# A change to a kernel

A Trainium2 kernel in raw Bass. Each change is traced through the code before it is run; then its result is given, and at the end why.

## The inputs

The reference program's inputs, by name, type and shape:

~~~text
x: float32 [100000, 64]
src: int32 [50000]
dst: int32 [50000]
edge_attr_32: float32 [50000, 32]
L1_gnn_W1n: float32 [64, 128]
L1_gnn_b1n: float32 [128]
L1_gnn_W2n: float32 [128, 64]
L1_gnn_b2n: float32 [64]
L1_gnn_W1e: float32 [32, 64]
L1_gnn_b1e: float32 [64]
L1_gnn_W2e: float32 [64, 64]
L1_gnn_b2e: float32 [64]
L1_gnn_res_w: float32 [1]
L1_gnn_dp_scale: float32 [1]
L1_gnn_gamma: float32 [64]
L1_gnn_beta: float32 [64]
~~~

## The kernel

This version passes the check below. Parts that the changes do not touch are left out, as marked.

~~~python
from contextlib import ExitStack
import concourse.bass as bass
from concourse import mybir
F32 = mybir.dt.float32
F16 = mybir.dt.float16
I32 = mybir.dt.int32
ALU = mybir.AluOpType
ACT = mybir.ActivationFunctionType
AX_X = mybir.AxisListType.X
P = 128
C = 64
CE = 32
N = 100000
E0 = 50000
T = 392
E = T * P
NC = 784
NP = NC * P
PADKEY = NP - 1
G = 7
NG = T // G
GC = G * C
NLO = 256
NHI = NP // NLO
ZROW = E
TROWS = E + P
SKIP = float(1 << 20)
# ... lines 28 to 31 left out
DCH = 28
NDC = NC // DCH
RW = 4
DW = RW + C
GR = 4
NGR = T // GR
TG = 14
NTR = NGR // TG
# ... lines 40 to 46 left out
    def next(self):
        self.n += 1
        self.previous = len(self.names)
        self.names = {}
    def sem(self, name):
        if name not in self.names:
            pool, k = self.sets[self.n % 2], len(self.names)
            if k == len(pool):
                pool.append(self.ctx.enter_context(self.nc.semaphore(f"phase{self.n % 2}_{k}")))
            self.names[name] = pool[k]
        return self.names[name]
    def landed(self, name, total):
        if name not in self.kept:
            self.kept[name] = Landed(self.ctx.enter_context(self.nc.semaphore(name)))
        return self.kept[name].next(total)
    def clear_previous(self, sp):
        for s in self.sets[1 - self.n % 2][:self.previous]:
            sp.sem_clear(s)
class Landed:
    def __init__(self, sem):
        self.sem, self.at, self.end = sem, 0, 0
    def next(self, total):
        self.at, self.end = self.end, self.end + total
        return self
def wait_apart(eng, passed, *waits):
    for sem, value in waits:
        eng.wait_ge(sem, value)
    eng.sem_inc(passed, 1)
class Chain:
    def __init__(self, eng, sem, base=0):
        self.eng, self.sem, self.base, self.n = eng, sem, base, 0
    def do(self, ins):
        ins.then_inc(self.sem, 1)
        self.n += 1
    def wait(self):
        self.eng.wait_ge(self.sem, self.base + self.n)
def turns(eng, n, body, last_apart=False):
    body(0)
    with eng.Fori(1, n - last_apart) as i:
        body(i)
    if last_apart:
        body(n - 1)
def later(i):
    return not isinstance(i, int) or i > 0
def reused(i, b, n):
    return later(i) or b >= n
def bcast(ap, n):
    return ap.unsqueeze(2).to_broadcast([ap.shape[0], ap.shape[1], n])
def program(nc, x, src, dst, attr_t, w1n, b1n, w2n, b2n, w1e, b1e, w2e, b2e, res_w, dp_scale, gamma, beta, out):
    with ExitStack() as ctx:
        def sb(name, shape, dt=F32):
            return ctx.enter_context(nc.sbuf_tensor(name, shape, dt))
        def psum(name, shape):
            return ctx.enter_context(nc.psum_tensor(name, shape, F32))
        def dram(name, shape):
            return nc.dram_tensor(name, shape, F32).ap()
        ph = Phase(nc, ctx)
        lowrow = [nc.dram_tensor(f"lowrow{a}", [E], F16).ap() for a in range(2)]
        node_tab = dram("node_tab", [NP, 4])
        s_rec = dram("s_rec", [E, DW])
        xn = dram("xn", [E, C])
        fe_nat = dram("fe_nat", [E, C])
        d_rec = dram("d_rec", [E, DW])
# ... lines 110 to 117 stand in the diff
        ones = sb("ones", [P, P])
        strict16 = sb("strict16", [P, P], F16)
        steps16 = sb("steps16", [P, NHI], F16)
# ... lines 121 to 126 stand in the diff
        beta_b = sb("beta_b", [P, C])
        key = sb("key", [P, 2, T])
        rank = sb("rank", [P, 2, T])
        skey_col = sb("skey_col", [P, 2, T])
        rdeg = sb("rdeg", [P, 2, T])
        TS = T + 2 * G
# ... lines 133 to 136 left out
        end_idx = sb("end_idx", [P, 2, TS], I32)
        scat_idx = sb("scat_idx", [P, 2, TS], I32)
        acc = sb("acc", [P, T, C])
# ... lines 140 to 166 left out
        cursor = [0]
# ... lines 168 to 182 left out
        class Norm:
# ... lines 184 to 207 left out
            def root(self, act, k):
                act.wait_ge(self.s_var, k + 1)
                nc.scalar.activation(self.r, self.r, ACT.Sqrt).then_inc(self.s_root, 1)
            def shift(self, dve, k):
                dve.wait_ge(self.s_root, k + 1)
                nc.vector.scalar_tensor_tensor(self.b, self.m, -0.5, self.r, ALU.mult, ALU.mult
                                               ).then_inc(self.s_shift, 1)
            def apply(self, act, rows, to, func, k, cols=None):
                cols = range(self.n) if cols is None else cols
# ... lines 217 to 224 left out
            def done(self, eng, k):
                eng.wait_ge(self.s_out, k + 1)
        def keys():
            ph.next()
            s_in, s_conv, s_low, s_turn, s_col, s_row, s_iota = (
                ph.sem(n) for n in ("k_in", "k_conv", "k_low", "k_turn", "k_col", "k_row", "k_iota"))
            s_zero, s_clear, s_const, s_par = (ph.sem(n) for n in ("k_zero", "k_clear", "k_const", "k_par"))
# ... lines 232 to 239 left out
            with nc.Block() as block:
                @block.sync
                def _(sp):
                    ph.clear_previous(sp)
                    for a, arr in enumerate((src, dst)):
                        sp.dma_start(raw[:, a, :].rearrange("p (b e) -> p b e", b=NTB),
                                     arr.rearrange("(b p e) -> p b e", b=NTB, p=TB)).then_inc(s_in, 16)
                    sp.dma_start(res_col[:], res_w.unsqueeze(0).to_broadcast([P, 1])).then_inc(s_par, 16)
                    sp.dma_start(dp_col[:], dp_scale.unsqueeze(0).to_broadcast([P, 1])).then_inc(s_par, 16)
                    sp.dma_start(gamma_b[:], gamma.unsqueeze(0).to_broadcast([P, C])).then_inc(s_par, 16)
                    sp.dma_start(beta_b[:], beta.unsqueeze(0).to_broadcast([P, C])).then_inc(s_par, 16)
                    sp.wait_ge(s_zero, 1)
                    for t in table:
                        sp.dma_start(t[ZROW:ZROW + P, :], zeros[:, 0:C]).then_inc(s_clear, 16)
                    sp.wait_ge(s_conv, 3)
                    for a in range(2):
                        sp.dma_start(lowrow[a].rearrange("(b p e) -> p b e", b=NTB, p=TB),
                                     row16[:, a, :].rearrange("p (b e) -> p b e", b=NTB)).then_inc(s_row, 16)
                    sp.wait_ge(s_row, 32)
                    sp.wait_ge(s_clear, 32)
                    sp.wait_ge(s_par, 64)
                @block.gpsimd
                def _(pool):
# ... lines 263 to 268 stand in the diff
                    pool.wait_ge(s_const, 4)
                    for m, op, fill in ((ident, ALU.not_equal, 1.0), (strict, ALU.is_gt, 0.0)):
                        nc.gpsimd.affine_select(out=m[:], in_=m[:], compare_op=op, fill=fill, base=0,
                                                pattern=[[1, P]], channel_multiplier=-1).then_inc(s_const, 1)
# ... lines 273 to 279 stand in the diff
                    nc.vector.tensor_scalar(low, raw, NLO - 1, None, ALU.bitwise_and).then_inc(s_low, 1)
                    nc.vector.tensor_copy(rowf, raw).then_inc(s_conv, 1)
                    dve.wait_ge(s_low, 1)
# ... lines 283 to 305 left out
                def _(pe):
                    pe.wait_ge(s_conv, 3)
                    pe.wait_ge(s_const, 6)
                    for a in range(2):
                        for j, rows in enumerate((rowf, rowl)):
                            for b in range(NTB):
                                nc.tensor.transpose(bank[2 * a + j][:, b * TB:(b + 1) * TB],
                                                    rows[:, a, b * P:(b + 1) * P], ident[0:TB, 0:TB]
                                                    ).then_inc(s_turn, 1)
        def tables():
            ph.next()
            s_hot, s_used, s_dve, s_pe, s_out, s_clear = (
                ph.sem(n) for n in ("t_hot", "t_used", "t_dve", "t_pe", "t_out", "t_clear"))
            cursor[0] = 0
            cnt = take(2, NC)
            tot = [take(2, NHI) for _ in range(3)]
            tab = take(NC, 4)
            XR = 4
            xr = [take(G, C) for _ in range(XR)]
            s_xin = [ph.landed(f"t_xin{b}", 16 * G * (XT // G // XR)).sem for b in range(XR)]
            s_xst = [ph.sem(f"t_xst{b}") for b in range(XR)]
            xview = xn.rearrange("(g k p) d -> g p k d", k=G, p=P)
            def turn_of(body):
                def turn(i):
                    for b in range(2):
                        for a in range(2):
                            body(i, b, a, i * 4 + b * 2 + a)
                return turn
            with nc.Block() as block:
# ... lines 335 to 344 left out
                def _(pool):
                    for g in range(XT // G):
# ... lines 347 to 349 left out
                        for k in range(G):
                            t = g * G + k
                            nc.gpsimd.indirect_dma_start(
                                xr[b][:, k, :], None, x,
# ... lines 354 to 365 stand in the diff
                    def hot(i, b, a, n):
                        if reused(i, b, 1):
                            dve.wait_ge(s_used, n - 1)
# ... lines 369 to 374 left out
                        ins.then_inc(s_hot, 1)
# ... lines 376 to 398 left out
                    for a in range(2):
                        for k, ps in ((0, bank[a]), (1, bank[6 + a])):
                            cols = slice(k * NHI, (k + 1) * NHI)
# ... lines 402 to 428 left out
        def ranks():
# ... lines 430 to 441 left out
            b1, b2 = take(1), take(C)
            at = [take(GR * P, parts=2 * CE) for _ in range(2)]
            zb, hid = take(GR * P), take(GR * P)
            fe = [take(GR, 2, C) for _ in range(2)]
            s_rec_in = [take(G, DW) for _ in range(G)]
            pos, lastp, any_ = take(T), take(T), take(T)
            s_build, s_big, s_rest, s_sum, s_x, s_pick, s_own = (
                [ph.sem(f"r_{n}{a}") for a in range(2)] for n in ("build", "big", "rest", "sum", "x", "pick", "own"))
            s_row = [[ph.sem(f"r_row{a}{b}") for b in range(2)] for a in range(2)]
            s_clear, s_w, s_z, s_zb, s_hid, s_mm, s_ft = (
                ph.sem("e_" + n) for n in ("clear", "w", "z", "zb", "hid", "mm", "ft"))
            s_at, s_fst = ([ph.sem(f"e_{n}{b}") for b in range(2)] for n in ("at", "fst"))
# ... lines 454 to 460 stand in the diff
            def each(a, i, body):
                for b in range(TG):
                    body(a, i, b, i * TG + b)
            def loops(eng, a, body, last_apart=False):
                turns(eng, NTR, lambda i: each(a, i, body), last_apart)
            with nc.Block() as block:
                @block.sync
                def _(sp):
                    ph.clear_previous(sp)
                    sp.wait_ge(s_clear, 2)
# ... lines 471 to 475 left out
                    def load(a, i, b, g):
                        if reused(i, b, 2):
                            sp.wait_ge(s_build[a], g - 1)
                        elif a:
                            sp.wait_ge(s_build[0], NGR)
                        sp.dma_start(rows16[b % 2], lowrow[a].unsqueeze(0)[:, bass.ds(g * (GR * P), GR * P)]
                                     .to_broadcast([P, GR * P])).then_inc(s_row[a][b % 2], 16)
# ... lines 483 to 530 left out
                def _(act):
# ... lines 532 to 548 left out
                    def record(i, b):
# ... lines 550 to 553 left out
                        act.dma_start(s_rec_in[r][:, :, RW:DW], xview[s]).then_inc(s_xr[r], 16)
# ... lines 555 to 561 left out
                    with act.Fori(1, FROM) as i:
                        each(1, i, split)
                    act.wait_ge(s_ready, 1)
                    act.wait_ge(s_xst, 16)
# ... lines 566 to 571 stand in the diff
                        pe.wait_ge(s_build[a], g + 1)
                        later_group = reused(i, b, 1)
# ... lines 574 to 621 left out
                def _(dve):
                    def own(a, i, b, g):
# ... lines 624 to 629 stand in the diff
                        t = bass.ds(g * GR + k, 1)
                        nc.vector.tensor_scalar(low_hot[b % 2][:, k, :], steps16[:, 0:NLO], low_col[:, a, t], None, ALU.is_equal)
                        nc.vector.tensor_scalar(high_hot[b % 2][:, k, :], steps16[:], high_col[:, a, t], None, ALU.is_equal)
                        nc.vector.tensor_scalar(same[b % 2][k], rows16[b % 2][:, k * P:GR * P], low_col[:, a, t], None, ALU.is_equal
                                                ).then_inc(s_own[a], 1)
                    def close(a, i, b, g):
# ... lines 636 to 638 left out
                        dve.wait_ge(s_own[a], g * GR + GR)
# ... lines 640 to 642 left out
                    def remain(a, i, b, g):
                        dve.wait_ge(s_big[a], g + 1)
                        for h in range(2):
                            ins = nc.vector.tensor_tensor(rest[(b + 1) % 2][:, h, :], bank[2 * a + h][:, 0:NHI],
                                                          big[(b + 1) % 2][:, h, :], ALU.subtract)
                        ins.then_inc(s_rest[a], 1)
                    def pick(a, i, b, g, k):
                        n = g * GR + k
                        dve.wait_ge(s_x[a], n + 1)
                        nc.vector.scalar_tensor_tensor(junk[k], bank[4 + k][:, 0:NHI], 1.0, high_hot[b % 2][:, k, :], ALU.mult, ALU.mult,
                                                       accum_out=rank[:, a, bass.ds(n, 1)]).then_inc(s_pick[a], 1)
# ... lines 654 to 667 stand in the diff
                        if isinstance(i, int):
                            return (i * TG + b + 1) // TG, (b + 1) % TG, g + 1
                        return (i, b + 1, g + 1) if b < TG - 1 else (i + 1, 0, g + 1)
# ... lines 671 to 689 left out
                    def assemble(a, rec, put):
                        c = asm
                        base, deg = looked[:, a, :, 2 * a], looked[:, a, :, 2 * a + 1]
# ... lines 693 to 743 left out
        class Sums:
# ... lines 745 to 756 left out
            def load(self, sp, i, b, g):
                if reused(i, b, 2):
                    sp.wait_ge(*self.summed(g - 1))
                elif b == 0:
                    sp.wait_ge(self.s_zero, 2)
                sp.dma_start(self.join_row[b % 2], joins[self.a].unsqueeze(0)[:, bass.ds(g * (G * P), G * P)]
                             ).then_inc(self.s_join[b % 2], 16)
# ... lines 764 to 789 left out
            def summed(self, n):
                return self.s_in, n * G
# ... lines 792 to 797 left out
        NB = 4
        TURN = 8
        NT = NG // TURN
        DH = DCH // 2
        assert NT * TURN == NG and NDC == 4 * NT and DH == 2 * G
        class Order:
# ... lines 804 to 811 left out
            def fetch(self, act):
                act.dma_start(self.meta, self.rec[:, 0:RW].rearrange("(t p) f -> p t f", p=P)).then_inc(self.s_in, 16)
            def fields(self, dve):
# ... lines 815 to 817 left out
                dve.wait_ge(self.s_in, 16)
                above = rdeg[:, a, :]
                c.do(nc.vector.tensor_scalar(above, m[:, :, 0], SKIP, None, ALU.is_ge))
                c.wait()
                c.do(nc.vector.scalar_tensor_tensor(skey_col[:, a, :], above, -SKIP, m[:, :, 0], ALU.mult, ALU.add))
# ... lines 823 to 829 stand in the diff
                    c.do(nc.vector.tensor_copy(src_idx[:, 0:T], m[:, :, 2]))
                    c.do(nc.vector.memset(src_idx[:, T:TS], 0))
                    c.do(nc.vector.memset(dst_idx[:, T:TS], 0))
                    c.do(nc.vector.tensor_copy(dst_idx[:, 0:T], skey_col[:, 1, :]))
                c.wait()
            def spot(self, b):
                return bank[b // 2][0:TB, 256 + b % 2 * P:256 + (b % 2 + 1) * P]
            def turn(self, pe):
                pe.wait_ge(self.s_dve, 2)
                for b in range(NTB):
                    nc.tensor.transpose(self.spot(b), skey_col[:, self.a, b * TB:(b + 1) * TB], ident[:]
                                        ).then_inc(self.s_turn, 1)
                pe.wait_ge(self.s_rows, NTB)
# ... lines 843 to 866 left out
            def landed(self, eng):
                eng.wait_ge(self.s_put, 32)
        def first_hop():
            ph.next()
            RD, NB = G, 4
            s_kr = [ph.sem(f"h_kr{b}") for b in range(2)]
            s_rec_in = [ph.sem(f"h_rec{b}") for b in range(NB)]
            s_st = [ph.sem(f"h_st{b}") for b in range(2)]
            s_dve, s_sel, s_tab, s_acc = (ph.sem(n) for n in ("h_dve", "h_sel", "h_tab", "h_acc"))
# ... lines 876 to 878 left out
            rec = [take(G, DW) for _ in range(NB)]
# ... lines 880 to 882 left out
            tb = [take(G, C) for _ in range(2)]
            sums = Sums("h", 0, [(2 * b, 2 * b + 1) for b in range(NB)])
            ln = Norm("h", G)
# ... lines 886 to 888 left out
            sview = s_rec.rearrange("(g k p) f -> g p k f", k=G, p=P)
# ... lines 890 to 894 left out
            with nc.Block() as block:
                @block.sync
                def _(sp):
                    ph.clear_previous(sp)
                    def d_record(g):
                        r, u = g % RD, g // RD
                        if u:
# ... lines 902 to 919 stand in the diff
                def _(pool):
                    for g in range(NG):
                        r, u = g % RD, g // RD
# ... lines 923 to 928 left out
                    for p in put_d:
                        pool.wait_ge(p.sem, p.end)
                @block.scalar
                def _(act):
# ... lines 933 to 936 left out
                    def group(i, b, g):
                        for k in range(G):
                            sums.hand_on(act, i, b, g, k)
                            if g + 1 < NG:
                                if k == 0:
                                    ln.root(act, g + 1)
                                rows = got[(b + 1) % NB]
# ... lines 944 to 966 left out
                def _(dve):
# ... lines 968 to 971 left out
                    def post(g):
                        b2 = g % 2
# ... lines 974 to 980 left out
                    def statistics(g):
                        dve.wait_ge(s_rec_in[g % NB], g // NB * 16 + 16)
# ... lines 983 to 985 left out
                    for g in range(NG):
                        dve.wait_ge(s_kr[g % 2], g // 2 * 16 + 16)
                        if g >= 2:
                            dve.wait_ge(*sums.summed(g - 1))
                        select(0, g, kr[g % 2], sel[g % 2], s_sel)
                        if g + 1 < NG:
                            statistics(g + 1)
                        if g:
# ... lines 994 to 1007 stand in the diff
            got = [take(G, C) for _ in range(NB)]
# ... lines 1009 to 1022 stand in the diff
                        body(i, b, i * TURN + b)
                turns(eng, NT, turn)
            def turn_of(body):
                def turn(i):
                    for b in range(TURN):
                        body(i, b, i * TURN + b)
# ... lines 1029 to 1058 left out
            def uses(i, b, n):
                return i * (TURN // n) + b // n
            with nc.Block() as block:
# ... lines 1062 to 1072 stand in the diff
                                sp.wait_ge(s_nfree[f], i)
                            sp.dma_start(cur[f], v1[f][i + dense * NT]).then_inc(s_nin[f], 16)
                        if dense is not None and 2 <= b < 4 and later(i):
                            sp.wait_ge(s_ndone[f], i)
                            sp.dma_start(vo[f][i + (dense * NT - 1)], res[f]).then_inc(s_nout[f], 16)
                    groups(sp, load)
                    if dense is not None:
                        for f in range(2):
                            sp.wait_ge(s_ndone[f], NT)
                            sp.dma_start(vo[f][dense * NT + NT - 1], res[f]).then_inc(s_nout[f], 16)
                        for f in range(2):
                            sp.wait_ge(s_nout[f], 16 * NT)
                @block.scalar
                def _(act):
                    if to_table is not None:
                        view = to_table[0:E, :].rearrange("(g k p) d -> g p k d", k=G, p=P)
                    def store(i, b, g):
                        if to_table is not None:
                            act.wait_ge(s_tab, g * 2)
                            act.dma_start(view[g - 1], tb[(b - 1) % 2]).then_inc(s_st[(b - 1) % 2], 16)
                    def apply_stage(i, b, rows):
# ... lines 1094 to 1102 stand in the diff
                                nln[b % 2].root(act, i * 4 + b // 2)
                            if k == 3 and reused(i, b, 1):
                                store(i, b, g)
                    if order is not None:
                        act_turns(act, turn_of(group))
                    else:
                        groups(act, group)
                    sums.hand_on(act, NT, 0, NG, 0)
# ... lines 1111 to 1129 stand in the diff
                            wait_apart(pool, passed, sums.summed(g - (NB - 1)))
                        for k in range(G):
                            t = g * G + k
                            nc.gpsimd.indirect_dma_start(
# ... lines 1134 to 1146 stand in the diff
                        pe.wait_ge(s_sel, g + 1)
                        if reused(i, b, NB):
                            pe.wait_ge(s_acc, g * 2 - 2 * (NB - 1))
                        pe.wait_ge(got_in[b % NB].sem, uses(i, b, NB) * (16 * G) + (got_in[b % NB].at + 16 * G))
# ... lines 1151 to 1156 left out
                def _(dve):
                    def post(i, b, g):
                        b2, cols = b % 2, bass.ds(g * G, G)
                        dve.wait_ge(*sums.summed(g + 1))
                        if to_table is not None:
                            if reused(i, b, 2):
                                dve.wait_ge(s_st[b2], uses(i, b, 2) * 16)
                            for c, (ps, rd) in enumerate(sums.halves(b, g, rdeg[:, a, :])):
                                nc.vector.tensor_tensor(tb[b2][:, c:G:2, :], ps, bcast(rd, C), ALU.mult
                                                        ).then_inc(s_tab, 1)
# ... lines 1167 to 1179 stand in the diff
                                                       ).then_inc(s_ndone[f], 1)
                    def stage_of_chunk(i, f, s, c):
                        k = i * 4 + s
# ... lines 1183 to 1202 left out
                        else:
                            c.do(nc.vector.scalar_tensor_tensor(res[f], h[f], 0.25, res[f], ALU.mult, ALU.add))
                            c.wait()
                        nln[f].stats(c, res[f], k)
                    def rows_in(i, b):
                        dve.wait_ge(got_in[b % NB].sem, uses(i, b, NB) * (16 * G) + (got_in[b % NB].at + 16 * G))
                    def turn(i):
                        nd = [Chain(dve, s_ndve[f], i * (4 + 4 * Norm.STEPS)) for f in range(2)]
                        for b in range(TURN):
                            g = i * TURN + b
                            dve.wait_ge(s_kr[b % 2], uses(i, b, 2) * 16 + 16)
                            if reused(i, b, 2):
                                dve.wait_ge(*sums.summed(g - 1))
                            select(a, g, kr[b % 2], sel[b % 2], s_sel)
# ... lines 1217 to 1228 stand in the diff
                    if order is not None:
                        dve_turns(dve, turn)
                    else:
                        turns(dve, NT, turn)
# ... lines 1233 to 1304 stand in the diff
            s_fe = [ph.sem(f"m_fe{b}") for b in range(2)]
            s_st = [ph.sem(f"m_st{b}") for b in range(2)]
            got_in = [ph.landed(f"got{b}", 16 * 2 * G * NT) for b in range(TURN)]
# ... lines 1308 to 1312 left out
            w1, w2, b1, b2 = take(P, parts=C), take(C), take(1), take(C)
# ... lines 1314 to 1321 left out
            flat = acc[:].rearrange("p t d -> p (t d)")
            def room(k, width):
# ... lines 1324 to 1327 left out
            sums = Sums("m", 1, [(5, 6)])
# ... lines 1329 to 1333 left out
            def slots(eng, body):
                def turn(i):
                    for b in range(TURN):
                        body(i, b, i * TURN + b)
# ... lines 1338 to 1358 left out
                    def turn(i):
                        for b in range(TURN):
                            load(i, b, i * TURN + b)
# ... lines 1362 to 1373 left out
                    def turn(i):
                        for b in range(TURN):
                            gather(i, b, i * TURN + b)
# ... lines 1377 to 1520 left out
        DG = 2 * G
        ND = T // DG
        def between(update, final):
# ... lines 1524 to 1541 left out
                def turn(i):
                    for b in range(4):
                        body(i, b, i * 4 + b)
                turns(eng, ND // 4, turn)
            with nc.Block() as block:
                @block.sync
                def _(sp):
                    ph.clear_previous(sp)
                    def load(i, b, g):
                        if later(i):
                            sp.wait_ge(s_st[b], i * stores + at[b])
                        sp.dma_start(cur[b], vx[g]).then_inc(s_in[b], 16)
                    groups(sp, load)
# ... lines 1555 to 1580 left out
                    def back(b, g):
                        cols = bass.ds(g * DG, DG)
                        ln.done(dve, g)
                        nc.vector.tensor_tensor(acc[:, cols, :], h[b % 2], bcast(sqd[:, cols], C), ALU.mult
                                                ).then_inc(s_h, 1)
                        nc.vector.tensor_tensor(y[b], h[b % 2], bcast(isq[:, cols], C), ALU.mult
                                                ).then_inc(s_done, 1)
# ... lines 1588 to 1596 left out
                def _(act):
                    nc.scalar.activation(isq, rdeg[:, 1, :], ACT.Sqrt).then_inc(s_cols, 1)
                    def store(b, g):
                        act.wait_ge(s_done, g + 1)
                        act.dma_start(vt[g], y[b]).then_inc(s_st[b], 16)
                        if update:
                            act.dma_start(vx[g], cur[b]).then_inc(s_st[b], 16)
# ... lines 1604 to 1615 left out
                if final:
                    @block.gpsimd
                    def _(pool):
                        def scatter(i, b, g):
                            wait_apart(pool, ph.sem("passed_pool"), (s_done, g + 1))
                            for k in range(DG):
                                nc.gpsimd.indirect_dma_start(
                                    out, bass.IndirectOffsetOnAxis(ap=sidx[b][:, k:k + 1], axis=0),
                                    cur[b][:, k, :], None, bounds_check=NP - 1, oob_is_err=False).then_inc(s_st[b], 16)
                        groups(pool, scatter)
                        for b in range(4):
                            pool.wait_ge(s_st[b], put_out[b].end)
        keys()
# ... lines 1629 to 1637 stand in the diff
            hop(1, table[0], end_idx[:, 1, :], to_table=table[1], dense=0 if layer == 2 else 3)
            hop(1, table[1], end_idx[:, 1, :], to_table=table[0], dense=1 if layer == 2 else None)
            hop(1, table[0], end_idx[:, 1, :], dense=2 if layer == 2 else None)
# ... lines 1641 to 1665 left out
~~~

## The check

Each version is built for the chip and then run in the instruction-level simulator with its race detector on. The run must end, and the outputs must be finite and agree with the reference within bounds. A version can fail by a data race, a semaphore race, a deadlock, NaN or inf, wrong values, a read of memory that it has not written, or a refusal by the build. The simulator fills memory that was never written with NaN and refuses most reads of bytes that still belong to an earlier tile. The race detector takes semaphore waits and drains, with what follows from them, as order. Queue order serves between TensorE's matmuls and transposes, except in the row-tile case below; on another engine it does not order a compute instruction's write after an earlier compute instruction's read, whatever the distance. It also counts as data races, when nothing orders them, two engines on one PSUM bank and 32-partition quadrant, reads included; two matmuls from different row tiles of one tiling mode into one bank and quadrant; and two Pool instructions in which different Q7 cores both read or both write the same 16 partitions, the cores being counted from each operand's start partition. A wait on an engine's compute instruction covers its earlier compute instructions. Most reads of SBUF or PSUM bytes last written under another tensor's name are refused, padding included.

## Change 1, to the kernel above

~~~diff
--- before.py
+++ after.py
@@ -110,8 +110,7 @@
         skey = [dram(f"skey{a}", [E]) for a in range(2)]
         joins = [dram(f"joins{a}", [E]) for a in range(2)]
         table = [dram(f"table{a}", [TROWS, C]) for a in range(2)]
-        z0 = dram("z0", [NP, C])
-        x1 = dram("x1", [NP, C])
+        x1 = dram("x1", [NP + E, C])
         xd = dram("xd", [E, C])
         ident = sb("ident", [P, P])
         strict = sb("strict", [P, P])
@@ -121,6 +120,7 @@
         lane_col = sb("lane_col", [P, 2])
         ones_row = sb("ones_row", [1, P])
         zeros = sb("zeros", [P, NC])
+        spare = sb("spare", [P, T], I32)
         res_col = sb("res_col", [P, 1])
         dp_col = sb("dp_col", [P, 1])
         gamma_b = sb("gamma_b", [P, C])
@@ -263,6 +263,7 @@
                     nc.gpsimd.memset(zeros[:], 0.0).then_inc(s_zero, 1)
                     nc.gpsimd.iota(whole, [[1, NHI]], base=0, channel_multiplier=0).then_inc(s_iota, 1)
                     nc.gpsimd.iota(lane, [[P, 2]], base=0, channel_multiplier=1).then_inc(s_iota, 1)
+                    nc.gpsimd.iota(spare[:], [[P, T]], base=NP, channel_multiplier=1).then_inc(s_iota, 1)
                     nc.gpsimd.memset(ident[:], 0.0).then_inc(s_const, 1)
                     for m in (strict, ones_row, ones):
                         nc.gpsimd.memset(m[:], 1.0).then_inc(s_const, 1)
@@ -273,7 +274,7 @@
                     pool.wait_ge(s_const, 6)
                 @block.vector
                 def _(dve):
-                    dve.wait_ge(s_iota, 2)
+                    dve.wait_ge(s_iota, 3)
                     nc.vector.tensor_copy(steps16[:], whole)
                     nc.vector.tensor_copy(lane_col[:], lane)
                     dve.wait_ge(s_in, 32)
@@ -354,12 +355,12 @@
                                 bass.IndirectOffsetOnAxis(ap=dst_idx[:, t:t + 1], axis=0)).then_inc(s_xin[b], 16)
                 @block.scalar
                 def _(act):
-                    z = z0.rearrange("(p c) d -> p (c d)", p=P)
-                    for k in range(C):
+                    z = x1[NP:NP + E, :].rearrange("(p c) d -> p (c d)", p=P)
+                    for k in range(T * C // NC):
                         act.dma_start(z[:, k * NC:(k + 1) * NC], zeros[:]).then_inc(s_clear, 16)
                     act.wait_ge(s_dve, 20)
                     act.dma_start(node_tab.rearrange("(p c) f -> p c f", p=P), tab).then_inc(s_out, 16)
-                    act.wait_ge(s_clear, 16 * C)
+                    act.wait_ge(s_clear, 16 * (T * C // NC))
                     act.wait_ge(s_out, 16)
                 @block.vector
                 def _(dve):
@@ -454,7 +455,7 @@
             s_asm, s_ready, s_rc = (ph.sem("d_" + n) for n in ("asm", "ready", "rc"))
             s_xr = [ph.sem(f"d_xr{b}") for b in range(G)]
             put_s = [ph.landed(f"d_puts{b}", 16 * G * (NG // G)) for b in range(G)]
-            FROM = NTR - NG // TG
+            FROM = NTR - NG // TG + 1
             NBAT = NGR // 2
             fview = fe_nat.rearrange("(m r k p) d -> m r p k d", r=2, k=GR, p=P)
             xview = xn.rearrange("(g k p) d -> g p k d", k=G, p=P)
@@ -566,6 +567,8 @@
                     both(FROM)
                     with act.Fori(FROM + 1, NTR) as i:
                         both(i)
+                    for b in range(TG):
+                        record(NTR, b)
                 @block.tensor
                 def _(pe):
                     def group(a, i, b, g):
@@ -624,6 +627,7 @@
                         dve.wait_ge(s_row[a][b % 2], i * (TG // 2 * 16) + (b // 2 * 16 + 16))
                         if reused(i, b, 2):
                             dve.wait_ge(s_x[a], (g - 1) * GR)
+                            dve.wait_ge(s_pick[a], (g - 1) * GR)
                         elif a and b == 0:
                             dve.wait_ge(s_x[0], T)
                     def build(a, i, b, g, k):
@@ -654,14 +658,15 @@
                     def step(a, i, b, g):
                         if ahead(i, b):
                             own(a, *after_of(i, b, g))
-                        for k in range(GR):
-                            if ahead(i, b):
+                            build(a, *after_of(i, b, g), 0)
+                        remain(a, i, b, g)
+                        pick(a, i, b, g, 0)
+                        if ahead(i, b):
+                            for k in range(1, GR):
                                 build(a, *after_of(i, b, g), k)
+                            close(a, *after_of(i, b, g))
+                        for k in range(1, GR):
                             pick(a, i, b, g, k)
-                            if k == 0:
-                                remain(a, i, b, g)
-                        if ahead(i, b):
-                            close(a, *after_of(i, b, g))
                     def ahead(i, b):
                         return not isinstance(i, int) or i * TG + b < NGR - 1
                     def after_of(i, b, g):
@@ -823,7 +828,19 @@
                 c.wait()
                 c.do(nc.vector.reciprocal(rdeg[:, a, :], m[:, :, 1]))
                 c.do(nc.vector.tensor_copy(end_idx[:, a, 0:T], m[:, :, 3]))
-                c.do(nc.vector.tensor_copy(scat_idx[:, a, 0:T], m[:, :, 0]))
+                if a:
+                    c.do(nc.vector.tensor_copy(scat_idx[:, a, 0:T], m[:, :, 0]))
+                else:
+                    own = m[:, :, 2]
+                    c.do(nc.vector.tensor_copy(own, spare[:]))
+                    c.wait()
+                    c.do(nc.vector.tensor_tensor(own, own, skey_col[:, a, :], ALU.subtract))
+                    c.wait()
+                    c.do(nc.vector.tensor_scalar(m[:, :, 0], m[:, :, 0], SKIP, None, ALU.is_ge))
+                    c.wait()
+                    c.do(nc.vector.tensor_tensor(own, own, m[:, :, 0], ALU.mult))
+                    c.wait()
+                    c.do(nc.vector.tensor_tensor(scat_idx[:, a, 0:T], own, skey_col[:, a, :], ALU.add))
                 c.do(nc.vector.memset(end_idx[:, a, T:TS], 0))
                 c.do(nc.vector.memset(scat_idx[:, a, T:TS], 0))
                 if a:
@@ -902,18 +919,23 @@
                             sp.wait_ge(put_d[r].sem, 16 * G * u)
                         sp.dma_start(drec[r][:, :, RW:DW], fview[g]).then_inc(s_drec[r], 16)
                         sp.dma_start(drec[r][:, :, 0:RW], d_meta[:, g * G:(g + 1) * G, :]).then_inc(s_drec[r], 16)
+                    def rows(g):
+                        if g >= NB:
+                            sp.wait_ge(*sums.summed(g - (NB - 1)))
+                        sp.dma_start(rec[g % NB], sview[g]).then_inc(s_rec_in[g % NB], 16)
                     def load(i, b, g):
-                        if g + 2 * RD < NG:
-                            d_record(g + 2 * RD)
                         if g >= 2:
                             sp.wait_ge(s_sel, g - 1)
                         load_keys(sp, 0, g, kr[b % 2], s_kr[b % 2])
                         sums.load(sp, i, b, g)
-                        if g >= NB:
-                            sp.wait_ge(*sums.summed(g - (NB - 1)))
-                        sp.dma_start(rec[b % NB], sview[g]).then_inc(s_rec_in[b % NB], 16)
+                        if g + 2 < NG:
+                            rows(g + 2)
+                        if g + 2 * RD < NG:
+                            d_record(g + 2 * RD)
                     for g in range(2 * RD):
                         d_record(g)
+                    rows(0)
+                    rows(1)
                     order.landed(sp)
                     groups(sp, load)
                 @block.gpsimd
@@ -994,14 +1016,15 @@
                             post(g - 1)
                     post(NG - 1)
                     dve.wait_ge(s_acc, 2 * NG)
-        def hop(a, source, idx, to_table=None, to_nodes=None, dense=None, ordered=None):
+        def hop(a, source, idx, to_table=None, to_nodes=None, dense=None, ordered=None, base=None):
             ph.next()
             s_kr = [ph.sem(f"h_kr{b}") for b in range(2)]
             got_in = [ph.landed(f"got{b}", 16 * G * (NG // NB)) for b in range(NB)]
             s_st = [ph.sem(f"h_st{b}") for b in range(2)]
-            put_out = [ph.landed(f"put{b}", 16 * G * (NG // 2) if to_nodes is not None else 0) for b in range(2)]
-            s_sel, s_tab, s_acc, s_scat, s_sidx = (
-                ph.sem(n) for n in ("h_sel", "h_tab", "h_acc", "h_scat", "h_sidx"))
+            put_out = ph.landed("put_nodes", 16 * T if to_nodes is not None else 0)
+            s_sel, s_tab, s_acc, s_scat, s_bdone, s_bdve = (
+                ph.sem(n) for n in ("h_sel", "h_tab", "h_acc", "h_scat", "b_done", "b_dve"))
+            s_bin, s_bst = ([ph.sem(f"{n}{f}") for f in range(2)] for n in ("b_in", "b_st"))
             s_nin, s_nfree, s_ndone, s_nout, s_ndve = (
                 [ph.sem(f"{n}{f}") for f in range(2)] for n in ("n_in", "n_free", "n_done", "n_stored", "n_dve"))
             cursor[0] = 0
@@ -1009,14 +1032,18 @@
             kr = [take(G, P) for _ in range(2)]
             sel = [take(G, P) for _ in range(2)]
             tb = [take(G, C) for _ in range(2)]
-            sidx = [take(G, dt=I32) for _ in range(2)]
             sums = Sums("h", a, [(2 * b, 2 * b + 1) for b in range(NB)])
+            if base is not None:
+                bcur, bh = [take(DH, C) for _ in range(2)], take(DH, C)
+                bln = Norm("nb", DH)
+                vx, v1b = (t.rearrange("(p j c) d -> j p c d", p=P, c=DH) for t in (x, x1[0:NP, :]))
+                first_chunk = base * (NG // 2)
             order = Order(ordered) if ordered is not None else None
             if dense is not None:
                 cur, h, res = ([take(DH, C) for _ in range(2)] for _ in range(3))
                 nln = [Norm(f"nl{f}", DH) for f in range(2)]
                 gb, bb = (t[:].unsqueeze(1).to_broadcast([P, DH, C]) for t in (gamma_b, beta_b))
-                v1, vo = ([t[:, :, f * DH:(f + 1) * DH, :] for f in range(2)] for t in node_chunks()[2:])
+                v1, vo = ([t[:, :, f * DH:(f + 1) * DH, :] for f in range(2)] for t in node_chunks())
             def groups(eng, body):
                 def turn(i):
                     for b in range(TURN):
@@ -1062,11 +1089,18 @@
                 @block.sync
                 def _(sp):
                     ph.clear_previous(sp)
+                    def load_base(i, m):
+                        f = m % 2
+                        if reused(i, m, 2):
+                            sp.wait_ge(s_bst[f], i * 32 + m // 2 * 16)
+                        sp.dma_start(bcur[f], vx[i * 4 + (m + first_chunk)]).then_inc(s_bin[f], 16)
                     def load(i, b, g):
                         if reused(i, b, 2):
                             sp.wait_ge(s_sel, g - 1)
                         load_keys(sp, a, g, kr[b % 2], s_kr[b % 2])
                         sums.load(sp, i, b, g)
+                        if base is not None and b % 2 == 0:
+                            load_base(i, b // 2)
                         f = b % 2
                         if dense is not None and b < 2:
                             if later(i):
@@ -1094,9 +1128,26 @@
                         f, s = b % 2, b // 2 % 4
                         of, func = ((cur, ACT.Relu), (h, ACT.Identity), (res, ACT.Relu), (res, ACT.Relu))[s]
                         nln[f].apply(act, of[f], h[f], func, i * 4 + b // 2, rows)
+                    def store_base(i, m):
+                        act.wait_ge(s_bdone, i * 4 + (m + 1))
+                        act.dma_start(v1b[i * 4 + (m + first_chunk)], bcur[m % 2]).then_inc(s_bst[m % 2], 16)
+                    def base_rows(i, b, k):
+                        m = b // 2
+                        if k == 0:
+                            bln.root(act, i * 4 + m)
+                            if reused(i, m, 1):
+                                if m:
+                                    store_base(i, m - 1)
+                                else:
+                                    store_base(i - 1, 3)
+                        if k == 0 and reused(i, m, 1):
+                            act.wait_ge(s_bdone, i * 4 + m)
+                        bln.apply(act, bcur[m % 2], bh, ACT.Relu, i * 4 + m, range(2 * k, 2 * k + 2))
                     def group(i, b, g):
                         for k in range(G):
                             sums.hand_on(act, i, b, g, k)
+                            if base is not None and b % 2:
+                                base_rows(i, b, k)
                             if dense is not None and (b or later(i)):
                                 apply_stage(i, b - 1, range(2 * k, 2 * k + 2))
                             if dense is not None and k == G - 2:
@@ -1111,19 +1162,16 @@
                     if dense is not None:
                         apply_stage(NT, -1, range(DH))
                     store(NT, 0, NG)
+                    if base is not None:
+                        store_base(NT - 1, 3)
+                        for f in range(2):
+                            act.wait_ge(s_bst[f], 16 * (NG // 4))
                     if to_table is not None:
                         for b in range(2):
                             act.wait_ge(s_st[b], 16 * (NG // 2))
                 @block.gpsimd
                 def _(pool):
                     passed = ph.sem("passed_pool")
-                    def scatter(g, b):
-                        wait_apart(pool, passed, (s_scat, g + 1))
-                        for k in range(G):
-                            nc.gpsimd.indirect_dma_start(
-                                to_nodes, bass.IndirectOffsetOnAxis(ap=sidx[b][:, k:k + 1], axis=0),
-                                tb[b][:, k, :], None, bounds_check=NP - 1, oob_is_err=False
-                            ).then_inc(put_out[b].sem, 16)
                     for g in range(NG):
                         b = g % NB
                         if g >= NB:
@@ -1134,13 +1182,17 @@
                                 got[b][:, k, :], None, source,
                                 bass.IndirectOffsetOnAxis(ap=idx[:, t:t + 1], axis=0)
                             ).then_inc(got_in[b].sem, 16)
-                        if to_nodes is not None and g >= 2:
-                            scatter(g - 2, g % 2)
                     if to_nodes is not None:
-                        for b in range(2):
-                            scatter(NG - 2 + b, b)
-                        for b in range(2):
-                            pool.wait_ge(put_out[b].sem, put_out[b].end)
+                        for f in range(2):
+                            pool.wait_ge(s_bst[f], 16 * (NG // 4))
+                        for g in range(NG):
+                            pool.wait_ge(s_scat, g + 1)
+                            for k in range(G):
+                                t = g * G + k
+                                nc.gpsimd.indirect_dma_start(
+                                    to_nodes, bass.IndirectOffsetOnAxis(ap=scat_idx[:, a, t:t + 1], axis=0),
+                                    acc[:, t, :], None, compute_op=ALU.add).then_inc(put_out.sem, 16)
+                        pool.wait_ge(put_out.sem, put_out.end)
                 @block.tensor
                 def _(pe):
                     def sum_group(i, b, g):
@@ -1167,13 +1219,18 @@
                         for ps, ac in sums.halves(b, g, acc):
                             nc.vector.tensor_tensor(ac, ac, ps, ALU.add).then_inc(s_acc, 1)
                         if to_nodes is not None:
-                            if reused(i, b, 2):
-                                dve.wait_ge(put_out[b2].sem, uses(i, b, 2) * (16 * G) + put_out[b2].at)
                             dve.wait_ge(s_acc, g * 2 + 2)
-                            nc.vector.tensor_scalar(sidx[b2], scat_idx[:, a, cols], 1.0, None, ALU.mult
-                                                    ).then_inc(s_sidx, 1)
-                            nc.vector.tensor_tensor(tb[b2], acc[:, cols, :], bcast(rdeg[:, a, cols], C), ALU.mult
-                                                    ).then_inc(s_scat, 1)
+                            nc.vector.scalar_tensor_tensor(acc[:, cols, :], acc[:, cols, :], 0.25,
+                                                           bcast(rdeg[:, a, cols], C), ALU.mult, ALU.mult
+                                                           ).then_inc(s_scat, 1)
+                    def base_stats(i, m):
+                        f, n = m % 2, i * 4 + m
+                        dve.wait_ge(s_bin[f], i * 32 + (m // 2 * 16 + 16))
+                        bln.stats(Chain(dve, s_bdve, n * Norm.STEPS), bcur[f], n)
+                    def base_sum(i, m):
+                        bln.done(dve, i * 4 + m)
+                        nc.vector.scalar_tensor_tensor(bcur[m % 2], bh, 0.25, bcur[m % 2], ALU.mult, ALU.add
+                                                       ).then_inc(s_bdone, 1)
                     def finish_chunk(i, f):
                         nln[f].done(dve, i * 4 + 3)
                         nc.vector.scalar_tensor_tensor(res[f], h[f], 0.25, res[f], ALU.mult, ALU.add
@@ -1217,12 +1274,21 @@
                             if dense is not None and (b or later(i)):
                                 nln[(b - 1) % 2].shift(dve, i * 4 + (b - 1) // 2)
                             rows_in(i, b)
+                            if base is not None and b % 2:
+                                bln.shift(dve, i * 4 + b // 2)
+                            if base is not None and b % 2 == 0 and (b or later(i)):
+                                if b:
+                                    base_sum(i, b // 2 - 1)
+                                else:
+                                    base_sum(i - 1, 3)
                             if dense is not None:
                                 stage_of_chunk(i, b % 2, b // 2, nd[b % 2])
                             if b:
                                 post(i, b - 1, g - 1)
                             elif later(i):
                                 post(i - 1, TURN - 1, g - 1)
+                            if base is not None and b % 2 == 0:
+                                base_stats(i, b // 2)
                         if dense is not None:
                             assert all(c.n == 4 + 4 * Norm.STEPS for c in nd)
                     sums.start(dve)
@@ -1233,72 +1299,14 @@
                     if dense is not None:
                         nln[1].shift(dve, NT * 4 - 1)
                     post(NT - 1, TURN - 1, NG - 1)
+                    if base is not None:
+                        base_sum(NT - 1, 3)
                     if dense is not None:
                         for f in range(2):
                             finish_chunk(NT - 1, f)
                     dve.wait_ge(s_acc, 2 * NG)
         def node_chunks():
-            return [t.rearrange("(p j c) d -> j p c d", p=P, c=DCH) for t in (x, z0, x1, out)]
-        def nodes_after_first():
-            ph.next()
-            s_in = [ph.sem(f"n_in{b}") for b in range(4)]
-            s_out = [ph.sem(f"n_out{b}") for b in range(4)]
-            s_dve, s_done, s_add = (ph.sem(n) for n in ("n_dve", "n_done", "n_add"))
-            cursor[0] = 0
-            flat = acc[:].rearrange("p t d -> p (t d)")
-            room = [flat[:, k * DCH * C:(k + 1) * DCH * C].rearrange("p (r d) -> p r d", d=C) for k in range(10)]
-            cur, zz, h = room[0:4], room[4:8], room[8:10]
-            ln = Norm("n", DCH)
-            vx, vz, v1, _ = node_chunks()
-            def chunks(eng, body):
-                def turn(i):
-                    for b in range(4):
-                        body(i, b, i * 4 + b)
-                turns(eng, NDC // 4, turn)
-            with nc.Block() as block:
-                @block.sync
-                def _(sp):
-                    ph.clear_previous(sp)
-                    def load(i, b, j):
-                        if later(i):
-                            sp.wait_ge(s_out[b], i * 16)
-                        sp.dma_start(cur[b], vx[j]).then_inc(s_in[b], 16)
-                        sp.dma_start(zz[b], vz[j]).then_inc(s_in[b], 16)
-                    chunks(sp, load)
-                @block.vector
-                def _(dve):
-                    def front(i, b, j):
-                        dve.wait_ge(s_in[b], i * 32 + 32)
-                        ln.stats(Chain(dve, s_dve, j * Norm.STEPS), cur[b], j)
-                        ln.shift(dve, j)
-                    def back(b, j):
-                        ln.done(dve, j)
-                        nc.vector.tensor_tensor(h[b % 2], h[b % 2], zz[b], ALU.add).then_inc(s_add, 1)
-                        dve.wait_ge(s_add, j + 1)
-                        nc.vector.scalar_tensor_tensor(cur[b], h[b % 2], 0.25, cur[b], ALU.mult, ALU.add
-                                                       ).then_inc(s_done, 1)
-                    def chunk(i, b, j):
-                        front(i, b, j)
-                        if reused(i, b, 1):
-                            back((b - 1) % 4, j - 1)
-                    chunks(dve, chunk)
-                    back(3, NDC - 1)
-                @block.scalar
-                def _(act):
-                    def store(b, j):
-                        act.wait_ge(s_done, j + 1)
-                        act.dma_start(v1[j], cur[b]).then_inc(s_out[b], 16)
-                    def chunk(i, b, j):
-                        ln.root(act, j)
-                        if reused(i, b, 2):
-                            act.wait_ge(s_done, j - 1)
-                        ln.apply(act, cur[b], h[b % 2], ACT.Relu, j)
-                        if reused(i, b, 1):
-                            store((b - 1) % 4, j - 1)
-                    chunks(act, chunk)
-                    store(3, NDC - 1)
-                    for b in range(4):
-                        act.wait_ge(s_out[b], 16 * (NDC // 4))
+            return [t.rearrange("(p j c) d -> j p c d", p=P, c=DCH) for t in (x1[0:NP, :], out)]
         def mlp_layer():
             ph.next()
             s_kr = [ph.sem(f"m_kr{b}") for b in range(2)]
@@ -1629,9 +1637,8 @@
         tables()
         ranks()
         first_hop()
-        hop(0, table[0], end_idx[:, 0, :], to_table=table[1], ordered=1)
-        hop(0, table[1], end_idx[:, 0, :], to_nodes=z0)
-        nodes_after_first()
+        hop(0, table[0], end_idx[:, 0, :], to_table=table[1], ordered=1, base=0)
+        hop(0, table[1], end_idx[:, 0, :], to_nodes=x1, base=1)
         mlp_layer()
         for layer in (2, 3):
             between(layer == 3, False)
~~~

### Trace

1. The hunks in order:
 - z0 goes; x1 grows to NP+E rows; `spare` [P,T] I32 is new.
 - keys(): one more Pool iota on s_iota; the DVE waits for 3.
 - tables(): 32 zero DMAs into x1[NP:NP+E].
 - ranks(): FROM 3 becomes 4, with a record tail; `own` gains a wait on s_pick; `step` is reordered.
 - Order.fields: a=0 computes scat_idx from `spare`.
 - first_hop SP: rows are loaded two groups ahead, d_record last.
 - hop: base work (bcur, bh, bln, s_bin, s_bst, s_bdone, s_bdve), scaling of acc in place, and scatter by accumulating DMA on put_nodes.
 - nodes_after_first goes.

2. Constants. T=392, G=7, NG=56, NT=7, TURN=8, DH=14, NGR=98, NTR=7, TG=14. The zero fill has E/P=392 rows of 64 per partition, 25088 elements, in 32 pieces of 784. `act.wait_ge(s_clear, 16 * (T * C // NC))` waits for 512, which is every one.

3. spare holds NP + 128t + p, at most NP+E-1=150527, so x1 bounds hold, and fp32 is exact there. It is written before s_iota reaches 3 and read in a later block.

4. Order.fields, a=0. `own` is m[:,:,2], filled by the s_in DMA; for a=0 the printed lines read it nowhere else. The steps give (spare - skey)*above + skey: the key for an edge below SKIP, a private spare row otherwise. `tensor_scalar(m[:, :, 0], ...)` overwrites m0 in place; its earlier readers (the above and skey ops) precede a `c.wait()`. Every dependent pair has a wait between. `pe.wait_ge(self.s_dve, 2)` counts only the first two ops, so the longer chain leaves it alone.

5. Does an index repeat? The old scatter dropped indices above NP-1 and wrote the rest plainly, so kept keys are one per node; spare rows are one per edge. The Trainium skill's DMA page says duplicates, or overlapping accumulates, lose additions. Here no two elements share a row.

6. The accumulate reads its destination. Rows 0..NP-1: base=0 stores chunks 0..27 and base=1 chunks 28..55 (6*4+3+28=55), each 14 rows by 128, 100352=NP in all. Hop 1 waits for its stores on ACT; hop 2's Pool waits `s_bst[f]` at 16*14=224 before the first scatter. Per f there are 2 stores a turn, 14 in 7 turns, so 224 is exact. Spare rows hold zeros. The DMA is fp32 to fp32 from the Pool queue, which that page requires for accumulate.

7. Source acc: `scalar_tensor_tensor(acc, acc, 0.25, rdeg)` follows `dve.wait_ge(s_acc, g * 2 + 2)`, then s_scat rises to g+1, which Pool awaits. acc is not written again in the phase. put_nodes gets 16*392, and Pool waits for `put_out.end`. The value x + 0.25*relu(norm) + 0.25*acc*rdeg equals the old 0.25*(h+z)+x.

8. Base pipeline, turn 0. SP loads m=0 at b=0 and m=1 at b=2; at b=4, m=2 waits s_bst[0]>=16. DVE runs stats(0) at the end of b=0 and shift(0) in b=1. ACT in group 1 runs root at k=0, then two rows per k, 14 in all. DVE at b=2 runs base_sum(0), raising s_bdone to 1. ACT at b=3 issues store 0. SP at b=4 has already issued everything groups 0 to 3 need, so no cycle appears there.

9. Turn i>0. Load m=0 waits 32i on s_bst[0]: store m=2 of the last turn went out at its b=7. Load m=1 at b=2 waits 32i on s_bst[1]: store 3 goes out in ACT group 1 after s_bdone=4i, which DVE raises at b=0. Both are reachable. Last trip: base_sum(6,3) after the final post, then store_base(6,3) awaits 28.

10. Can shift at odd b lock with ACT? Root needs only `hand_on(b,0)` and s_var. PE waits s_acc for groups up to g-4, long posted. ACT's `store` at k=3 needs post(b-1), which DVE issues after that shift, after root at k=0. At even b, base_sum needs ACT group b-1, whose k=3 store needs post(b-2), done a turn earlier. The circle stays open.

11. Single buffers bh, r, b. ACT waits s_bdone>=4i+m before rewriting bh; stats(m) follows base_sum(m-1), whose `bln.done` covers ACT's reads. bcur[f] is reloaded only after its store landed, which lies behind apply and sum. s_bst increments on one f never overlap, since the next load needs the previous store.

12. ranks `step`. remain(g) writes rest[(g+1)%2], last read by x of g-1. It no longer follows pick(g,0), yet pick(g-1,3) in the previous step waited s_x>=4g. That covers it, g=97 included.

13. high_hot: building g+1 overwrites what pick(g-1) read; the new `dve.wait_ge(s_pick[a], (g - 1) * GR)` with g+1 gives 4g, all picks of g-1. They were issued one step earlier, so no self-wait.

14. close(g+1) now precedes picks 1..3 of g, so s_build no longer covers those picks. Could PE overwrite bank 4+k early? PE's waits there (after `later_group`) are left out, as are the first lines of close. Picks carry their own s_pick increments, and nothing printed makes s_build the guard. This stays open in a small way.

15. FROM=4: records for i=4,5,6 and the tail NTR=7 make 4*14=56=NG. The slot arithmetic of `record` is left out; b%7 repeats evenly over 14.

16. first_hop: rows(g+2) waits summed(g-1), so groups up to g-2 are done, and slot (g+2)%4 belonged to g-2. The same load already waits that for joins. rows(0) and rows(1) precede order.landed; s_rec is filled in ranks, where put_s is local, so its wait belongs to that block.
 Moving d_record last alters no count.

17. Space: spare adds 1568 bytes; base takes 10752 bytes plus Norm scratch, against 21504 for a dense hop's buffers. The total cannot be formed. Semaphores grow by about a dozen at most.

18. Weighing. No certain fault was found. The riskiest new access is the accumulating scatter into x1, closed by `pool.wait_ge(s_bst[f], 16 * (NG // 4))` and the zeroed spare rows. The doubt left is the unseen PE guard of banks 4 to 7 in ranks, which would be a data race. A pass is expected.

Verdict before the run: it passes the check (chance of passing: 75 in 100).

### Result

The version passed the check. It also gave the right result on a Trainium2 chip.

## Why change 1 passed

A near version failed with a data race:

~~~text
RaceCondition: Single-core race (core 0)
READ(x1) without proper synchronization with prior op WRITE(x1) that updates put_nodes to 16, but this READ only waited on put_nodes >= 0. Both are SDMA packets (numbered per (queue, engine) ring, over the whole run, in the order their producers registered them): prior is packet #2744 on SWDGE queue 0 (qPoolDynamic) engine 0; current is packet #2745 on SWDGE queue 0 (qPoolDynamic) engine 0: same ring (engine 0), but no packet from #2744 up to (not including) #2745 carries DMB, and a bit on the later packet itself orders nothing before it. Remedy: DMB on the earlier packet (or one between them) [cut]
[cut]
~~~

From that version to this one (the hunks that bear on the fault; 4 others are left out):

~~~diff
--- before.py
+++ after.py
@@ -111,5 +111,5 @@
         joins = [dram(f"joins{a}", [E]) for a in range(2)]
         table = [dram(f"table{a}", [TROWS, C]) for a in range(2)]
-        x1 = dram("x1", [NP + P, C])
+        x1 = dram("x1", [NP + E, C])
         xd = dram("xd", [E, C])
         ident = sb("ident", [P, P])
@@ -264,5 +264,5 @@
                     nc.gpsimd.iota(whole, [[1, NHI]], base=0, channel_multiplier=0).then_inc(s_iota, 1)
                     nc.gpsimd.iota(lane, [[P, 2]], base=0, channel_multiplier=1).then_inc(s_iota, 1)
-                    nc.gpsimd.iota(spare[:], [[0, T]], base=NP, channel_multiplier=1).then_inc(s_iota, 1)
+                    nc.gpsimd.iota(spare[:], [[P, T]], base=NP, channel_multiplier=1).then_inc(s_iota, 1)
                     nc.gpsimd.memset(ident[:], 0.0).then_inc(s_const, 1)
                     for m in (strict, ones_row, ones):
@@ -355,6 +356,10 @@
                 @block.scalar
                 def _(act):
+                    z = x1[NP:NP + E, :].rearrange("(p c) d -> p (c d)", p=P)
+                    for k in range(T * C // NC):
+                        act.dma_start(z[:, k * NC:(k + 1) * NC], zeros[:]).then_inc(s_clear, 16)
                     act.wait_ge(s_dve, 20)
                     act.dma_start(node_tab.rearrange("(p c) f -> p c f", p=P), tab).then_inc(s_out, 16)
+                    act.wait_ge(s_clear, 16 * (T * C // NC))
                     act.wait_ge(s_out, 16)
                 @block.vector
~~~

The riskiest access is the run of 392 accumulating scatters into `x1`, issued with no wait on `put_nodes` between them. It holds only if no row appears twice. Kept edges use their key; edges at or above SKIP use `spare`, filled by `[[P, T]], base=NP, channel_multiplier=1`. That gives NP + 128t + p, one row per edge, 100352 to 150527, inside `x1 = dram("x1", [NP + E, C])`. That keys are one per node is inferred from the earlier plain scatter.

The near version had `[[0, T]]`, so every column t named the same 128 rows, NP + p, in an `x1` of NP + P rows. Its message says a READ of x1 follows the WRITE that takes `put_nodes` to 16, having waited only for 0, on one ring with no DMB. The pair is likely the first scatter and the next one meeting on such a row. The deciding rule, in the message and on the Trainium skill's DMA page, is that the same queue does not order an accumulate's read after an earlier DMA's write; that page adds that a write landing between an accumulate's read and its own write is lost. Here the larger spare area is zeroed by 32 DMAs, awaited by `act.wait_ge(s_clear, 16 * (T * C // NC))`, that is 512. The base rows stored in this hop are guarded by `pool.wait_ge(s_bst[f], 16 * (NG // 4))`, 224; those stored in the hop before are covered by that hop's own `act.wait_ge(s_bst[f], 16 * (NG // 4))`.

The trace in hindsight. The forecast was right. Step 5 decided it: "spare rows are one per edge", with step 3's bound of 150527 and step 6's 224, all of which recount. Step 10's "a turn earlier" should read one group earlier: the DVE issues post(b-2) in its pass for b-1, while a turn is eight groups. Steps 12, 14 and 15 rest on left-out lines: the reader of `rest`, the increments in `close`, and the slot arithmetic of `record`. Step 16's "so its wait belongs to that block" is a guess about the unseen wait on `put_s`. Step 5 infers unique keys from the old scatter. The run settles step 14's doubt about banks 4 to 7 for the simulator; the correct chip result shows no harm there but does not name the guard. Step 17's space and semaphore doubt is settled by the build.

To carry over. When a plain scatter that drops unwanted rows becomes a train of accumulating DMAs with no wait between them, work out the dump index for every column: each row must be named once across all the DMAs, not only within one, and a row whose sum is used later must be initialised first.
